# A change to a kernel

A Trainium2 kernel in raw Bass. Each change is traced through the code before it is run; then its result is given, and at the end why.

## The inputs

The reference program's inputs, by name, type and shape:

~~~text
L0_attn_x: float32 [4, 512, 128]
L0_attn_w_qkv: float32 [384, 128]
L0_attn_w_o: float32 [128, 128]
L0_ffn_Wqkv: float32 [6, 128, 3072]
L0_ffn_q_scale: float32 [6, 64]
L0_ffn_k_scale: float32 [6, 64]
L0_ffn_Wo: float32 [6, 1024, 128]
L0_ffn_ln_g: float32 [6, 128]
L0_ffn_ln_b: float32 [6, 128]
L0_ffn_W1: float32 [6, 128, 682]
L0_ffn_b1: float32 [6, 682]
L0_ffn_W2: float32 [6, 341, 128]
L0_ffn_b2: float32 [6, 128]
~~~

## The kernel

This version passes the check below. Parts that the changes do not touch are left out, as marked.

~~~python
from contextlib import ExitStack
import concourse.bass as bass
import numpy as np
from concourse import mybir
F32 = mybir.dt.float32
BF16 = mybir.dt.bfloat16
F32R = mybir.dt.float32r
ALU = mybir.AluOpType
ACT = mybir.ActivationFunctionType
AX_X = mybir.AxisListType.X
P = 128
SEQS, SEQ = 4, 512
TPS = SEQ // P
DEPTH = 6
PASSES = 2
HEADS, DH = 16, 64
INNER = HEADS * DH
HALF = INNER // 2
UH = HEADS // 2
PAIRS = UH // 2
WIN = 32
WPT = P // WIN
KEYS = 2 * WIN
HID = int(P * 4 * 2 / 3)
CHUNKS = [(c, min(P, HID - c)) for c in range(0, HID, P)]
NCH = len(CHUNKS)
UPS = 2 * TPS
UPL = UPS * SEQS
UPP = UPL * DEPTH
QK_SCALE = 8.0
DV = DH + 1
NORM_LIMIT = 1e12
EPS = 1e-5
MASKED = -1e30
ONE, DMA_ONE = 1, 16
BLOCKS = 6
HS = SEQ // 2
MEAN_AT, VAR_AT, SPREAD_AT, GATED_AT, DOWN_AT = 3, 4, 5, 6, 7
TAIL = UPS
def rotary_base():
    half = np.arange(0, DH, 2, dtype=np.float32)
    inv_freq = (1.0 / np.float32(10000.0) ** (half / np.float32(DH))).astype(np.float32)
    t = np.arange(SEQ, dtype=np.float32)
    freqs = t[:, None] * inv_freq[None, :]
    freqs = np.concatenate([freqs, freqs], -1)
    base = (half + 0.4 * DH) / (1.4 * DH)
    power = (t - SEQ // 2) / (WIN // 2)
    scale = base[None, :].astype(np.float64) ** power[:, None]
    scale = np.concatenate([scale, scale], -1)
    cos, sin = np.cos(freqs.astype(np.float64)), np.sin(freqs.astype(np.float64))
    sign = np.where(np.arange(DH) < DH // 2, 1.0, -1.0)
    out = np.empty((2, 2, SEQ, DH))
    for qk, s in enumerate((scale, 1.0 / scale)):
        out[0, qk] = cos * s
        out[1, qk] = sin * s * sign
    out = out.reshape(2, 2, TPS, P, DH).transpose(3, 2, 0, 1, 4)
    return np.ascontiguousarray(out.astype(np.float32))
def score_mask():
    ws, hp, q, first, g, key = np.meshgrid(
        np.arange(2), np.arange(2), np.arange(WIN), np.arange(2), np.arange(2), np.arange(KEYS), indexing="ij")
    prev = key < WIN
    seen = np.where(prev, key >= q, key - WIN <= q)
    seen &= ~((first == 0) & (g == 0) & (ws == 0) & prev)
    return np.where(seen, 0.0, MASKED).reshape(P, 2, 2 * KEYS)
def build(nc, x, w_qkv, w_o, Wqkv, Wo, W1, W2, scales_dram, vecs_dram, rot_dram, mask_dram, ident_dram, out):
    ctx = ExitStack()
    with ctx:
        def sb(name, shape, dt=F32):
            return ctx.enter_context(nc.sbuf_tensor(name, shape, dt))
        def sem(name):
            return ctx.enter_context(nc.semaphore(name))
# ... lines 72 to 75 left out
        minus_half = sb("minus_half", [P, UH * 2])
# ... lines 77 to 92 left out
        xs_hi = [sb(f"xs_hi{i}", [P, SEQ], F32R) for i in range(2)]
        xs_lo = [sb(f"xs_lo{i}", [P, SEQ], F32R) for i in range(2)]
        sq = sb("sq", [P, 2 * UH, DH])
        sq_half = sb("sq_half", [P, 2 * UH, DH // 2])
        rotated = sb("rotated", [P, 4, 2, UH, DH])
        rot_c = [rotated[:, h, :, :, :] for h in range(2)]
        rot_s = [rotated[:, 2 + h, :, :, :] for h in range(2)]
        xtok = rotated[:, 0:2, :, :, :].rearrange("p i a h d -> p (i a h d)").rearrange("p (n d) -> p n d", d=P)
        mac_fd = [rotated[:, s, 0, :, :].rearrange("p h d -> p (h d)") for s in range(SEQS)]
        mac_sq = [rotated[:, s, 1, :, :].rearrange("p h d -> p (h d)") for s in range(SEQS)]
        ss = [sb(f"ss{h}", [P, 2 * UH]) for h in range(2)]
        rn = [sb(f"rn{h}", [P, 2 * UH]) for h in range(2)]
        qt = [sb(f"qt{h}", [P, PAIRS, P]) for h in range(2)]
        kt = [sb(f"kt{h}", [P, PAIRS, WIN + SEQ]) for h in range(2)]
        vn = [sb(f"vn{h}", [P, UH, DV]) for h in range(2)]
# ... lines 108 to 120 left out
        var = sb("var", [P, TPS])
        rstd = sb("rstd", [P, TPS])
# ... lines 123 to 132 left out
        tr0, tr1, s_ps, f_ps = (ctx.enter_context(nc.psum_tensor(n, [P, 512], F32)) for n in ("tr0", "tr1", "s_ps", "f_ps"))
        o_ps = ctx.enter_context(nc.psum_tensor("o_ps", [P, 2, 512], F32))
        qk_ps = ctx.enter_context(nc.psum_tensor("qk_ps", [P, 2, 512], F32))
        wide = [tr0, tr1, f_ps, s_ps]
        gated_banks = [tr0, tr1, f_ps]
        consts_in = sem("consts_in")
        consts_ready = sem("consts_ready")
        zeros_ready = sem("zeros_ready")
# ... lines 141 to 152 left out
        w1_split = sem("w1_split")
        xs_in = sem("xs_in")
        xs_hi_ready = sem("xs_hi_ready")
        xs_split = sem("xs_split")
        qk_ready = sem("qk_ready")
        v_ready = sem("v_ready")
        sq_ready = sem("sq_ready")
        halved = sem("halved")
        ss_ready = sem("ss_ready")
        rot_parts = sem("rot_parts")
        rot_added = sem("rot_added")
        rn_ready = sem("rn_ready")
        qkn_ready = sem("qkn_ready")
# ... lines 166 to 170 left out
        max_ready = sem("max_ready")
        dif_ready = sem("dif_ready")
# ... lines 173 to 180 left out
        rden_ready = sem("rden_ready")
        on_ready = sem("on_ready")
        otp_ready = sem("otp_ready")
        ot_ready = sem("ot_ready")
        y_ready = sem("y_ready")
        y_added = sem("y_added")
# ... lines 187 to 191 left out
        fvar_ready = sem("fvar_ready")
        frstd_ready = sem("frstd_ready")
        frb_ready = sem("frb_ready")
        fn_ready = sem("fn_ready")
        fn_hi_ready = sem("fn_hi_ready")
        fn_split = sem("fn_split")
        gated_ps = sem("gated_ps")
        gate_ready = sem("gate_ready")
        hid_ready = sem("hid_ready")
# ... lines 201 to 219 left out
        def slots(p):
            return range(p * UPP - 2, (p + 1) * UPP + TAIL)
        def live(p, u):
            return p * UPP <= u < (p + 1) * UPP
        def ffn_of(p, n, at):
            it = n // UPS - 1
            return it if n % UPS == at and p * SEQS * DEPTH <= it < (p + 1) * SEQS * DEPTH else None
        def staged_for(p, n, at):
            it = n // UPS + 1
            return it if live(p, n) and n % UPS == at and it < (p + 1) * SEQS * DEPTH else None
        def layer_slot(p, n):
            return (n // UPL, n % UPL) if live(p, n) else (0, -1)
        def layers_done(p, it):
            return max(0, it - SEQS * (p * DEPTH) - SEQS + 1) + p * SEQS * DEPTH
# ... lines 234 to 245 left out
            def load_wo(g):
                sp.wait_ge(y_ready, ONE + UPL * max(0, g - 1))
                sp.dma_start(wo[g % 2][:, :, :, :, :].rearrange("p c g b n -> p (c g b n)"), Wo[g % DEPTH, :, :]).then_inc(wo_in, 16)
            def load_w1(g):
                sp.wait_ge(w1_split, ONE + g)
                sp.dma_start(w1[:, :], W1[g % DEPTH, :, :]).then_inc(w1_in, 16)
# ... lines 252 to 313 left out
            sp.wait_ge(out_done, 16)
        @block.gpsimd
        def _(pool):
            for released in (halved, rn_ready, rot_added, w1_split, frstd_ready):
                pool.sem_inc(released, ONE)
            for h in range(2):
                nc.gpsimd.memset(vtail[h][:, :, :], 0.0).then_inc(zeros_ready, 1)
                nc.gpsimd.memset(kt[h][:, :, :], 0.0).then_inc(zeros_ready, 1)
                nc.gpsimd.memset(vn[h][:, :, DH:DV], 1.0).then_inc(zeros_ready, 1)
            nc.gpsimd.memset(mean_mat[:, :], 1.0 / P).then_inc(zeros_ready, 1)
            nc.gpsimd.memset(minus_half[:, :], -0.5).then_inc(zeros_ready, 1)
            nc.gpsimd.memset(xs[:, 0:1], 0.0).then_inc(zeros_ready, 1)
            nc.gpsimd.memset(fs[:, 0:1], 0.0).then_inc(zeros_ready, 1)
            pool.wait_ge(zeros_ready, 10)
            def split_low(g, b):
                k = g * BLOCKS + b
# ... lines 330 to 333 left out
            def split_w1(g):
                pool.wait_ge(w1_hi_ready, g + 1)
                nc.gpsimd.tensor_tensor(w1_lo[:, :], w1[:, :], w1_hi[:, :], ALU.subtract).then_inc(w1_split, 1)
            def rotary_tables(g, t):
                pool.wait_ge(rot_parts, ONE + UPL * max(0, g - 1))
                pool.wait_ge(vecs_in, 32)
                pool.wait_ge(consts_in, 48)
                nc.gpsimd.tensor_tensor(rot[g % 2][:, t, :, :, :].rearrange("p c a d -> p c (a d)"),
                                        rot_base[:, t, :, :, :].rearrange("p c a d -> p c (a d)"),
                                        scales[:, g % DEPTH, :, :].rearrange("p a d -> p (a d)").unsqueeze(1).to_broadcast([P, 2, 2 * DH]),
                                        ALU.mult).then_inc(rot_ready, 1)
            def half_squares(U):
                pool.wait_ge(sq_ready, ONE + U + 1)
                pool.wait_ge(ss_ready, ONE + U)
                nc.gpsimd.tensor_tensor(sq_half[:, :, :], sq[:, :, 0:DH // 2], sq[:, :, DH // 2:DH], ALU.add).then_inc(halved, 1)
            def add_rotated(U):
                pool.wait_ge(rot_parts, ONE + U + 1)
                h = U % 2
                nc.gpsimd.tensor_tensor(rot_c[h], rot_c[h], rot_s[h], ALU.add).then_inc(rot_added, 1)
            def inverse_norms(U):
                pool.wait_ge(ss_ready, ONE + U + 1)
                pool.wait_ge(qkn_ready, ONE + max(0, U - 1))
                h = U % 2
                nc.gpsimd.tensor_tensor(rn[h][:, :], ss[h][:, :], minus_half[:, :], ALU.pow).then_inc(rn_ready, 1)
            def macaron_std(n):
                s = n % SEQS
                pool.wait_ge(mvar_ready, n + 1)
                nc.gpsimd.tensor_tensor(mac_rstd[:, s, :], mac_var[:, s, :], minus_half[:, 0:TPS], ALU.pow).then_inc(mrstd_ready, 1)
            for t in range(TPS):
                rotary_tables(0, t)
            for b in range(BLOCKS):
                split_low(0, b)
            for p in range(PASSES):
                for s in range(SEQS):
                    macaron_std(2 * p * SEQS + s)
                for n in slots(p):
                    if live(p, n + 2):
                        half_squares(n + 2)
                    g, m = layer_slot(p, n)
                    if m == 9:
                        split_w1(g)
# ... lines 375 to 378 left out
                            rotary_tables(g + 1, (m - 13) // 4)
                    if live(p, n + 2):
                        add_rotated(n + 2)
                        inverse_norms(n + 2)
                    if (it := ffn_of(p, n, VAR_AT)) is not None:
                        pool.wait_ge(fvar_ready, ONE + it + 1)
                        nc.gpsimd.tensor_tensor(rstd[:, :], var[:, :], minus_half[:, 0:TPS], ALU.pow).then_inc(frstd_ready, 1)
                if p == 0:
                    for s in range(SEQS):
                        macaron_std(SEQS + s)
        @block.scalar
        def _(act):
            for released in (sq_ready, qt_ready, kt_ready, prob_ready, pt_ready, vn_ready, ot_ready, fd_ready, fsq_ready,
                             fn_hi_ready, gate_ready):
                act.sem_inc(released, ONE)
            act.wait_ge(consts_in, 48)
            nc.scalar.activation(ident16[:, :], ident[:, :], ACT.Copy).then_inc(consts_ready, 1)
# ... lines 396 to 398 left out
            def macaron_squares(n):
                s = n % SEQS
                act.wait_ge(mcen_ready, n + 1)
                nc.scalar.activation(mac_sq[s], wide[s][:, :], ACT.Square).then_inc(msq_ready, 1)
                nc.scalar.activation(mac_fd[s], wide[s][:, :], ACT.Copy).then_inc(mfd_ready, 1)
            def split_high(g, b):
                k = g * BLOCKS + b
                act.wait_ge(block_in[k % 2], 16 * (k // 2 + 1))
                act.wait_ge(v_ready, ONE + UPL * max(0, g - 1))
                nc.scalar.activation(wqkv_hi[g % 2][:, b * HALF:(b + 1) * HALF], staging[k % 2][:, :], ACT.Copy
                                     ).then_inc(wqkv_hi_ready, 1)
            def split_w1_high(g):
                act.wait_ge(w1_in, 16 * g + 16)
                act.wait_ge(gated_ps, ONE + 2 * NCH * SEQS * g)
                nc.scalar.activation(w1_hi[:, :], w1[:, :], ACT.Copy).then_inc(w1_hi_ready, 1)
            def tokens_high(it):
                act.wait_ge(xs_in, 32 * it + 32)
                act.wait_ge(v_ready, ONE + UPS * max(0, it - 1))
                nc.scalar.activation(xs_hi[it % 2][:, :], xs[:, :], ACT.Copy).then_inc(xs_hi_ready, 1)
            def squares(U):
                act.wait_ge(qk_ready, ONE + U + 1)
                act.wait_ge(halved, ONE + U)
                nc.scalar.activation(sq[:, :, :].rearrange("p a d -> p (a d)"), qk_ps[:, :, :].rearrange("p a n -> p (a n)"),
                                     ACT.Square).then_inc(sq_ready, 1)
            def queries(U):
                act.wait_ge(qtp_ready, ONE + U + 1)
                act.wait_ge(s_ready, ONE + max(0, U - 1))
                nc.scalar.activation(qt[U % 2][:, :, :].rearrange("p a n -> p (a n)"), tr0[:, :], ACT.Copy).then_inc(qt_ready, 1)
            def keys(U):
                act.wait_ge(ktp_ready, ONE + U + 1)
                at = WIN + U // 2 % TPS * P
                nc.scalar.activation(kt[U % 2][:, :, at:at + P], tr1[:, :].rearrange("p (a n) -> p a n", a=PAIRS),
                                     ACT.Copy).then_inc(kt_ready, 1)
            def exps(U):
                act.wait_ge(dif_ready, ONE + U + 1)
                nc.scalar.activation(prob[U % 2][:, :, :], prob[U % 2][:, :, :], ACT.Exp, scale=QK_SCALE).then_inc(prob_ready, 1)
            def values(U):
                TG, h = U // 2, U % 2
                act.wait_ge(v_ready, ONE + U + 1)
                act.wait_ge(vs_in[h], TG * 16 + DMA_ONE)
                act.wait_ge(vtail_in[h], TG * 16 + DMA_ONE)
                act.wait_ge(o_ready, ONE + max(0, U - 1))
                nc.scalar.activation(vn[h][:, :, 0:DH], tr0[:, :].rearrange("p (h d) -> p h d", d=DH), ACT.Copy).then_inc(vn_ready, 1)
            def weights_out(U):
                act.wait_ge(ptp_ready, ONE + U + 1)
                act.wait_ge(o_ready, ONE + max(0, U - 1))
                nc.scalar.activation(pt[U % 2][:, :, :].rearrange("p a n -> p (a n)"), tr1[:, :], ACT.Copy).then_inc(pt_ready, 1)
            def outputs(U):
                act.wait_ge(otp_ready, ONE + U + 1)
                act.wait_ge(y_ready, ONE + max(0, U - 1))
                nc.scalar.activation(ot[U % 2][:, :, :, :, :, :].rearrange("p a b c d q -> p (a b c d q)"), tr0[:, :],
                                     ACT.Copy).then_inc(ot_ready, 1)
            def centred(it):
                act.wait_ge(fcen_ready, ONE + it + 1)
                nc.scalar.activation(fsq[:, :], f_ps[:, :], ACT.Square).then_inc(fsq_ready, 1)
                nc.scalar.activation(fd[:, :], f_ps[:, :], ACT.Copy).then_inc(fd_ready, 1)
            def normed_high(it):
                l = it // SEQS % DEPTH
                act.wait_ge(fn_ready, ONE + it + 1)
                act.wait_ge(gated_ps, ONE + 2 * NCH * it)
                nc.scalar.activation(fn_hi[:, :], fd[:, :], ACT.Identity, bias=vecs[:, l, 1:2]).then_inc(fn_hi_ready, 1)
            def gates(it):
                l = it // SEQS % DEPTH
                for i in range(2 * NCH):
                    j, (_, m) = i // 2, CHUNKS[i // 2]
                    k = 2 * NCH * it + i
                    act.wait_ge(gated_ps, ONE + k + 1)
                    act.wait_ge(hid_ready, ONE + max(0, k - 2))
                    nc.scalar.activation(gate[i % 3][0:m, :], gated_banks[i % 3][0:m, HS:SEQ], ACT.Gelu,
                                         bias=vecs[0:m, l, 3 + NCH + j:4 + NCH + j]).then_inc(gate_ready, 1)
            for b in range(BLOCKS):
                split_high(0, b)
            act.wait_ge(vecs_in, 32)
            for p in range(PASSES):
                for s in range(SEQS):
                    macaron_squares(2 * p * SEQS + s)
                act.wait_ge(zeros_ready, 10)
                tokens_high(p * SEQS * DEPTH)
                for n in slots(p):
                    if live(p, n):
                        queries(n)
                        keys(n)
                    if live(p, n - 1):
                        exps(n - 1)
                    if live(p, n + 2):
                        squares(n + 2)
                    if live(p, n):
                        values(n)
                    if live(p, n - 1):
                        weights_out(n - 1)
                    g, m = layer_slot(p, n)
                    if g + 1 < PASSES * DEPTH and m >= 0 and m % 4 == 2 and m // 4 < BLOCKS:
                        split_high(g + 1, m // 4)
                    if m == 8:
                        split_w1_high(g)
                    if live(p, n - 2):
                        outputs(n - 2)
                    if (it := staged_for(p, n, 1)) is not None:
                        tokens_high(it)
                    if (it := ffn_of(p, n, MEAN_AT)) is not None:
                        centred(it)
                    if (it := ffn_of(p, n, SPREAD_AT)) is not None:
                        normed_high(it)
                    if (it := ffn_of(p, n, GATED_AT)) is not None:
                        gates(it)
                if p == 0:
                    for s in range(SEQS):
                        macaron_squares(SEQS + s)
                    act.wait_ge(tw_ready, 1)
                    nc.scalar.activation(wvT[:, :], tr0[:, 0:P], ACT.Copy)
                    nc.scalar.activation(woT[:, :], tr0[:, P:2 * P], ACT.Copy).then_inc(tw_out, 1)
                    act.wait_ge(vsum_ps, 1)
                    nc.scalar.activation(vsum[:, :], tr1[:, 0:SEQS], ACT.Copy).then_inc(vsum_ready, 1)
# ... lines 512 to 514 left out
                                     ACT.Copy).then_inc(tokens_ready, 1)
        @block.vector
        def _(dve):
            for released in (ss_ready, rot_parts, qkn_ready, max_ready, dif_ready, rden_ready, on_ready, y_added, xs_split,
                             fvar_ready, fn_ready, fn_split, hid_ready, xa_ready):
                dve.sem_inc(released, ONE)
            dve.wait_ge(consts_in, 48)
            dve.wait_ge(zeros_ready, 10)
            nc.vector.tensor_tensor(centre_mat[:, :], ident[:, :], mean_mat[:, :], ALU.subtract).then_inc(consts_ready, 1)
            dve.wait_ge(vecs_in, 32)
            def macaron_variance(n):
# ... lines 526 to 532 left out
            def macaron_ln(n0):
                for s in range(SEQS):
                    macaron_variance(n0 + s)
                for s in range(SEQS):
                    macaron_out(n0 + s)
            def tokens_low(it):
                dve.wait_ge(xs_hi_ready, it + 1)
                nc.vector.tensor_tensor(xs_lo[it % 2][:, :], xs[:, :], xs_hi[it % 2][:, :].bitcast(F32), ALU.subtract
                                        ).then_inc(xs_split, 1)
            def rotate(U):
                h, t, g = U % 2, U // 2 % TPS, U // UPL
                dve.wait_ge(sq_ready, ONE + U + 1)
                dve.wait_ge(ktp_ready, ONE + max(0, U - 1))
                if U % UPL == 0:
                    dve.wait_ge(rot_ready, TPS * (g + 1))
                src = qk_ps[:, :, :].rearrange("p a (h d) -> p a h d", d=DH)
                def part(sin, lo, n):
                    return rot[g % 2][:, t, sin, :, lo:lo + n].unsqueeze(2).to_broadcast([P, 2, UH, n])
                nc.vector.tensor_tensor(rot_c[h], src, part(0, 0, DH), ALU.mult)
                H2 = DH // 2
                dve.wait_ge(rot_added, ONE + max(0, U - 1))
                for lo in (0, H2):
                    to = H2 - lo
                    last = nc.vector.tensor_tensor(rot_s[h][:, :, :, to:to + H2], src[:, :, :, lo:lo + H2], part(1, lo, H2), ALU.mult)
                last.then_inc(rot_parts, 1)
            def square_sums(U):
                dve.wait_ge(halved, ONE + U + 1)
                dve.wait_ge(rn_ready, ONE + max(0, U - 1))
                nc.vector.tensor_reduce(ss[U % 2][:, :], sq_half[:, :, :], AX_X, ALU.add).then_inc(ss_ready, 1)
            def normalise(U):
                h = U % 2
                dve.wait_ge(rot_added, ONE + U + 1)
                dve.wait_ge(rn_ready, ONE + U + 1)
                folded = rot_c[h].rearrange("p a h d -> p (a h) d")
                nc.vector.scalar_tensor_tensor(folded, rn[h][:, :].unsqueeze(2).to_broadcast([P, 2 * UH, DH]), NORM_LIMIT,
                                               folded, ALU.min, ALU.mult).then_inc(qkn_ready, 1)
            def row_maxima(U):
                dve.wait_ge(s_ready, ONE + U + 1)
                nc.vector.tensor_reduce(row_max[U % 2][:, :], s_ps[:, :].rearrange("p (a k) -> p a k", k=KEYS), AX_X, ALU.max
                                        ).then_inc(max_ready, 1)
            def differences(U):
                dve.wait_ge(max_ready, ONE + U + 1)
                dve.wait_ge(ptp_ready, ONE + max(0, U - 1))
                nc.vector.tensor_tensor(prob[U % 2][:, :, :], s_ps[:, :].rearrange("p (a k) -> p a k", k=KEYS),
                                        row_max[U % 2][:, :].unsqueeze(2).to_broadcast([P, 2 * PAIRS, KEYS]), ALU.subtract
                                        ).then_inc(dif_ready, 1)
            def weighed():
                return o_ps[:, :, 0:PAIRS * DV].rearrange("p g (a d) -> p g a d", d=DV)
            def output_norm(U):
                dve.wait_ge(o_ready, ONE + U + 1)
                nc.vector.reciprocal(rden[:, :, :].unsqueeze(3), weighed()[:, :, :, DH:DV]).then_inc(rden_ready, 1)
                dve.wait_ge(rden_ready, ONE + U + 1)
                dve.wait_ge(otp_ready, ONE + max(0, U - 1))
                nc.vector.tensor_tensor(on[U % 2][:, :, :, :], weighed()[:, :, :, 0:DH],
                                        rden[:, :, :].unsqueeze(3).to_broadcast([P, 2, PAIRS, DH]), ALU.mult).then_inc(on_ready, 1)
            def add_output(U):
                dve.wait_ge(y_ready, ONE + U + 1)
                dve.wait_ge(y_added, ONE + U)
                s, t = U // UPS % SEQS, U // 2 % TPS
                cols = xa[:, s, t * P:(t + 1) * P]
                nc.vector.tensor_tensor(cols, tr1[:, 0:P], cols, ALU.add).then_inc(y_added, 1)
            def variance(it):
                dve.wait_ge(fvarp_ready, ONE + it + 1)
                nc.vector.tensor_scalar(var[:, :], f_ps[:, 0:TPS], EPS, None, ALU.add).then_inc(fvar_ready, 1)
            def spread(it):
                l = it // SEQS % DEPTH
                dve.wait_ge(frb_ready, ONE + it + 1)
                nc.vector.scalar_tensor_tensor(fd[:, :], fd[:, :], vecs[:, l, 0:1], f_ps[:, :], ALU.mult, ALU.mult).then_inc(fn_ready, 1)
            def normed_low(it):
                l = it // SEQS % DEPTH
                dve.wait_ge(fn_hi_ready, ONE + it + 1)
                nc.vector.scalar_tensor_tensor(fn_lo[:, :], fd[:, :], vecs[:, l, 1:2], fn_hi[:, :].bitcast(F32), ALU.add, ALU.subtract
                                               ).then_inc(fn_split, 1)
            def hidden(it):
                l = it // SEQS % DEPTH
                for i in range(2 * NCH):
                    j, (_, m) = i // 2, CHUNKS[i // 2]
                    half = slice((i % 2) * HS, (i % 2 + 1) * HS)
                    dve.wait_ge(gate_ready, ONE + 2 * NCH * it + i + 1)
                    nc.vector.scalar_tensor_tensor(hid[j][0:m, half], gated_banks[i % 3][0:m, 0:HS], vecs[0:m, l, 3 + j:4 + j],
                                                   gate[i % 3][0:m, :], ALU.add, ALU.mult).then_inc(hid_ready, 1)
            def add_ffn(it):
                l, s = it // SEQS % DEPTH, it % SEQS
                dve.wait_ge(fy_ready, ONE + it + 1)
                nc.vector.scalar_tensor_tensor(xa[:, s, :], f_ps[:, :], vecs[:, l, 2:3], xa[:, s, :], ALU.add, ALU.add).then_inc(xa_ready, 1)
            for p in range(PASSES):
                if p == 0:
                    dve.wait_ge(x0_ready, SEQS)
                macaron_ln(2 * p * SEQS)
                tokens_low(p * SEQS * DEPTH)
                for n in slots(p):
                    if live(p, n + 2):
                        rotate(n + 2)
                        square_sums(n + 2)
                    if live(p, n + 1):
                        normalise(n + 1)
                    if live(p, n - 2):
                        add_output(n - 2)
                    if live(p, n):
                        row_maxima(n)
                        differences(n)
                    if live(p, n - 1):
                        output_norm(n - 1)
                    if (it := staged_for(p, n, 1)) is not None:
                        tokens_low(it)
                    if (it := ffn_of(p, n, VAR_AT)) is not None:
                        variance(it)
                    if (it := ffn_of(p, n, SPREAD_AT)) is not None:
                        spread(it)
                        normed_low(it)
                    if (it := ffn_of(p, n, GATED_AT)) is not None:
                        hidden(it)
                    if (it := ffn_of(p, n, DOWN_AT)) is not None:
                        add_ffn(it)
                dve.wait_ge(xa_ready, ONE + SEQS * DEPTH * (p + 1))
                for s in range(SEQS):
                    nc.vector.scalar_tensor_tensor(x0[:, s, :], xa[:, s, :], 0.5, x0[:, s, :], ALU.mult, ALU.add
# ... lines 650 to 660 left out
        def _(pe):
# ... lines 662 to 671 left out
            def macaron_ln(n0):
                for s in range(SEQS):
                    pe.wait_ge(x0_ready, SEQS * (n0 // SEQS + 1))
                    nc.tensor.matmul(wide[s][:, :], centre_mat[:, :], x0[:, s, :], start=True, stop=True).then_inc(mcen_ready, 1)
                for s in range(SEQS):
                    pe.wait_ge(mfd_ready, n0 + s + 1)
                    for c in range(TPS):
                        last = nc.tensor.matmul(wide[s][:, c:c + 1], mac_sq[s][:, c * P:(c + 1) * P], mean_mat[:, 0:1],
                                                start=True, stop=True)
                    last.then_inc(mvarp_ready, 1)
                for s in range(SEQS):
                    pe.wait_ge(mrstd_ready, n0 + s + 1)
                    for c in range(TPS):
                        last = nc.tensor.matmul(wide[s][:, c * P:(c + 1) * P], mac_rstd[:, s, c:c + 1].to_broadcast([P, P]),
                                                ident[:, :], start=True, stop=True)
                    last.then_inc(mrb_ready, 1)
            def project(dst, U, part):
                it, h, g, t = U // UPS, U % 2, U // UPL, U // 2 % TPS
                tok = slice(t * P, (t + 1) * P)
                hi, lo = xs_hi[it % 2][:, tok], xs_lo[it % 2][:, tok]
                cols = slice(part * INNER + h * HALF, part * INNER + (h + 1) * HALF)
                nc.tensor.matmul(dst, hi, wqkv_hi[g % 2][:, cols], start=True, stop=False)
                nc.tensor.matmul(dst, hi, wqkv_lo[g % 2][:, cols], start=False, stop=False)
                return nc.tensor.matmul(dst, lo, wqkv_hi[g % 2][:, cols], start=False, stop=True)
            def project_qk(U):
                pe.wait_ge(rot_parts, ONE + U)
                if U % UPS == 0:
                    pe.wait_ge(xs_split, ONE + U // UPS + 1)
                if U % UPL == 0:
                    pe.wait_ge(wqkv_split, BLOCKS * (U // UPL + 1))
                project(qk_ps[:, 0, :], U, 0)
                project(qk_ps[:, 1, :], U, 1).then_inc(qk_ready, 1)
            def project_v(U):
                pe.wait_ge(qt_ready, ONE + U + 1)
                project(tr0[:, :], U, 2).then_inc(v_ready, 1)
            def heads_major(p, U):
                h = U % 2
                pe.wait_ge(qkn_ready, ONE + U + 1)
                if live(p, U - 3):
                    pe.wait_ge(ot_ready, ONE + U - 2)
                else:
                    pe.wait_ge(vn_ready, ONE + U)
                if (it := ffn_of(p, U - 1, GATED_AT)) is not None:
                    pe.wait_ge(hid_ready, ONE + 2 * NCH * (it + 1))
                for a in range(PAIRS):
                    last = nc.tensor.transpose(tr0[:, a * P:(a + 1) * P],
                                               rot_c[h][:, 0, 2 * a:2 * a + 2, :].rearrange("p h d -> p (h d)"), ident[:, :])
                last.then_inc(qtp_ready, 1)
                if live(p, U - 3):
                    pe.wait_ge(y_added, ONE + U - 2)
                else:
                    pe.wait_ge(kt_ready, ONE + U)
                    pe.wait_ge(pt_ready, ONE + max(p * UPP, U - 1))
                for a in range(PAIRS):
                    last = nc.tensor.transpose(tr1[:, a * P:(a + 1) * P],
                                               rot_c[h][:, 1, 2 * a:2 * a + 2, :].rearrange("p h d -> p (h d)"), ident[:, :])
                last.then_inc(ktp_ready, 1)
            def scores(U):
                h, t = U % 2, U // 2 % TPS
                pe.wait_ge(dif_ready, ONE + U)
                nc.tensor.matmul(s_ps[:, :], ident16[:, :], mask[:, min(t, 1), :].unsqueeze(1).to_broadcast([P, PAIRS, 2 * KEYS]),
                                 start=True, stop=False, skip_group_check=True)
# ... lines 734 to 746 left out
            def prob_major(p, U):
                pe.wait_ge(prob_ready, ONE + U + 1)
                if live(p, U + 1):
                    pe.wait_ge(kt_ready, ONE + U + 2)
                else:
                    pe.wait_ge(y_added, ONE + U - 1)
                for a in range(PAIRS):
                    last = nc.tensor.transpose(tr1[:, a * P:(a + 1) * P],
                                               prob[U % 2][:, 2 * a:2 * a + 2, :].rearrange("p g k -> p (g k)"), ident[:, :])
                last.then_inc(ptp_ready, 1)
# ... lines 757 to 809 left out
            def spread(it):
                pe.wait_ge(frstd_ready, ONE + it + 1)
                for c in range(TPS):
                    last = nc.tensor.matmul(f_ps[:, c * P:(c + 1) * P], rstd[:, c:c + 1].to_broadcast([P, P]), ident[:, :],
                                            start=True, stop=True)
                last.then_inc(frb_ready, 1)
            def gated(p, n, it):
                pe.wait_ge(fn_split, ONE + it + 1)
                pe.wait_ge(ot_ready, ONE + min(n - 1, (p + 1) * UPP))
                pe.wait_ge(y_added, ONE + min(n - 1, (p + 1) * UPP))
                pe.wait_ge(w1_split, ONE + it // SEQS + 1)
                for i in range(2 * NCH):
                    c, m = CHUNKS[i // 2]
                    half = slice((i % 2) * HS, (i % 2 + 1) * HS)
                    if i >= 3:
                        pe.wait_ge(hid_ready, ONE + 2 * NCH * it + i - 2)
                    for part in range(2):
                        dst = gated_banks[i % 3][0:m, part * HS:(part + 1) * HS]
                        cols = slice(part * HID + c, part * HID + c + m)
                        nc.tensor.matmul(dst, w1_hi[:, cols], fn_hi[:, half], start=True, stop=False)
                        nc.tensor.matmul(dst, w1_hi[:, cols], fn_lo[:, half], start=False, stop=False)
                        last = nc.tensor.matmul(dst, w1_lo[:, cols], fn_hi[:, half], start=False, stop=True)
                    last.then_inc(gated_ps, 1)
# ... lines 833 to 838 left out
            for p in range(PASSES):
                macaron_ln(2 * p * SEQS)
                pe.wait_ge(mac_ready, 2 * p * SEQS + SEQS)
                for n in slots(p):
                    if live(p, n):
                        heads_major(p, n)
                    if live(p, n + 2):
                        project_qk(n + 2)
                    if live(p, n):
                        project_v(n)
                    if live(p, n - 1):
                        prob_major(p, n - 1)
                    if live(p, n):
# ... lines 852 to 892 left out
def wo_rows_by_pair(w):
    return w.reshape(DEPTH, HEADS // 4, 2, 2, DH, P).transpose(0, 2, 4, 1, 3, 5).reshape(DEPTH, P, -1)
def kernel(**inputs):
# ... lines 896 to 916 left out
    args = [nc.dram_tensor(name, a.shape, mybir.dt.from_np(a.dtype), kind="ExternalInput").ap()
            for name, a in arrays.items()]
    out = nc.dram_tensor("out", (SEQS * SEQ, P), F32, kind="ExternalOutput").ap()
# ... lines 920 to 923 left out
~~~

## The check

Each version is built for the chip and then run in the instruction-level simulator with its race detector on. The run must end, and the outputs must be finite and agree with the reference within bounds. A version can fail by a data race, a semaphore race, a deadlock, NaN or inf, wrong values, a read of memory that it has not written, or a refusal by the build. The simulator fills memory that was never written with NaN and refuses most reads of bytes that still belong to an earlier tile.

## Change 1, to the kernel above

~~~diff
--- before.py
+++ after.py
@@ -29,14 +29,14 @@
 UPP = UPL * DEPTH
 QK_SCALE = 8.0
 DV = DH + 1
-NORM_LIMIT = 1e12
+SQUARE_FLOOR = 1e-24
 EPS = 1e-5
 MASKED = -1e30
 ONE, DMA_ONE = 1, 16
 BLOCKS = 6
 HS = SEQ // 2
-MEAN_AT, VAR_AT, SPREAD_AT, GATED_AT, DOWN_AT = 3, 4, 5, 6, 7
-TAIL = UPS
+MEAN_AT, VAR_AT, SPREAD_AT, NORM_AT, GATED_AT, DOWN_AT, ADD_AT = 3, 4, 5, 6, 7, 8, 9
+TAIL = UPS + 2
 def rotary_base():
     half = np.arange(0, DH, 2, dtype=np.float32)
     inv_freq = (1.0 / np.float32(10000.0) ** (half / np.float32(DH))).astype(np.float32)
@@ -54,7 +54,7 @@
         out[0, qk] = cos * s
         out[1, qk] = sin * s * sign
     out = out.reshape(2, 2, TPS, P, DH).transpose(3, 2, 0, 1, 4)
-    return np.ascontiguousarray(out.astype(np.float32))
+    return np.ascontiguousarray(0.5 * out.astype(np.float32))
 def score_mask():
     ws, hp, q, first, g, key = np.meshgrid(
         np.arange(2), np.arange(2), np.arange(WIN), np.arange(2), np.arange(2), np.arange(KEYS), indexing="ij")
@@ -93,7 +93,6 @@
         xs_hi = [sb(f"xs_hi{i}", [P, SEQ], F32R) for i in range(2)]
         xs_lo = [sb(f"xs_lo{i}", [P, SEQ], F32R) for i in range(2)]
         sq = sb("sq", [P, 2 * UH, DH])
-        sq_half = sb("sq_half", [P, 2 * UH, DH // 2])
         rotated = sb("rotated", [P, 4, 2, UH, DH])
         rot_c = [rotated[:, h, :, :, :] for h in range(2)]
         rot_s = [rotated[:, 2 + h, :, :, :] for h in range(2)]
@@ -101,7 +100,12 @@
         mac_fd = [rotated[:, s, 0, :, :].rearrange("p h d -> p (h d)") for s in range(SEQS)]
         mac_sq = [rotated[:, s, 1, :, :].rearrange("p h d -> p (h d)") for s in range(SEQS)]
         ss = [sb(f"ss{h}", [P, 2 * UH]) for h in range(2)]
-        rn = [sb(f"rn{h}", [P, 2 * UH]) for h in range(2)]
+        ss_raw = sb("ss_raw", [P, 2 * UH])
+        ss_log = sb("ss_log", [P, 2 * UH])
+        guess = [sb(f"guess{h}", [P, 2 * UH]) for h in range(2)]
+        three = sb("three", [P, 2 * UH])
+        residue = sb("residue", [P, 2 * UH])
+        rn = sb("rn", [P, 2 * UH])
         qt = [sb(f"qt{h}", [P, PAIRS, P]) for h in range(2)]
         kt = [sb(f"kt{h}", [P, PAIRS, WIN + SEQ]) for h in range(2)]
         vn = [sb(f"vn{h}", [P, UH, DV]) for h in range(2)]
@@ -134,7 +138,7 @@
         o_ps = ctx.enter_context(nc.psum_tensor("o_ps", [P, 2, 512], F32))
         qk_ps = ctx.enter_context(nc.psum_tensor("qk_ps", [P, 2, 512], F32))
         wide = [tr0, tr1, f_ps, s_ps]
-        gated_banks = [tr0, tr1, f_ps]
+        gated_banks = [f_ps, tr0, tr1]
         consts_in = sem("consts_in")
         consts_ready = sem("consts_ready")
         zeros_ready = sem("zeros_ready")
@@ -157,7 +161,10 @@
         qk_ready = sem("qk_ready")
         v_ready = sem("v_ready")
         sq_ready = sem("sq_ready")
-        halved = sem("halved")
+        summed = sem("summed")
+        logs_ready = sem("logs_ready")
+        guess_ready = sem("guess_ready")
+        newton_step = sem("newton_step")
         ss_ready = sem("ss_ready")
         rot_parts = sem("rot_parts")
         rot_added = sem("rot_added")
@@ -222,8 +229,8 @@
         def live(p, u):
             return p * UPP <= u < (p + 1) * UPP
         def ffn_of(p, n, at):
-            it = n // UPS - 1
-            return it if n % UPS == at and p * SEQS * DEPTH <= it < (p + 1) * SEQS * DEPTH else None
+            it = (n - at) // UPS - 1
+            return it if (n - at) % UPS == 0 and p * SEQS * DEPTH <= it < (p + 1) * SEQS * DEPTH else None
         def staged_for(p, n, at):
             it = n // UPS + 1
             return it if live(p, n) and n % UPS == at and it < (p + 1) * SEQS * DEPTH else None
@@ -314,12 +321,13 @@
             sp.wait_ge(out_done, 16)
         @block.gpsimd
         def _(pool):
-            for released in (halved, rn_ready, rot_added, w1_split, frstd_ready):
+            for released in (rn_ready, rot_added, qkn_ready, w1_split, frstd_ready):
                 pool.sem_inc(released, ONE)
             for h in range(2):
                 nc.gpsimd.memset(vtail[h][:, :, :], 0.0).then_inc(zeros_ready, 1)
                 nc.gpsimd.memset(kt[h][:, :, :], 0.0).then_inc(zeros_ready, 1)
                 nc.gpsimd.memset(vn[h][:, :, DH:DV], 1.0).then_inc(zeros_ready, 1)
+            nc.gpsimd.memset(three[:, :], 3.0)
             nc.gpsimd.memset(mean_mat[:, :], 1.0 / P).then_inc(zeros_ready, 1)
             nc.gpsimd.memset(minus_half[:, :], -0.5).then_inc(zeros_ready, 1)
             nc.gpsimd.memset(xs[:, 0:1], 0.0).then_inc(zeros_ready, 1)
@@ -342,19 +350,28 @@
                                         rot_base[:, t, :, :, :].rearrange("p c a d -> p c (a d)"),
                                         scales[:, g % DEPTH, :, :].rearrange("p a d -> p (a d)").unsqueeze(1).to_broadcast([P, 2, 2 * DH]),
                                         ALU.mult).then_inc(rot_ready, 1)
-            def half_squares(U):
-                pool.wait_ge(sq_ready, ONE + U + 1)
-                pool.wait_ge(ss_ready, ONE + U)
-                nc.gpsimd.tensor_tensor(sq_half[:, :, :], sq[:, :, 0:DH // 2], sq[:, :, DH // 2:DH], ALU.add).then_inc(halved, 1)
             def add_rotated(U):
                 pool.wait_ge(rot_parts, ONE + U + 1)
                 h = U % 2
                 nc.gpsimd.tensor_tensor(rot_c[h], rot_c[h], rot_s[h], ALU.add).then_inc(rot_added, 1)
             def inverse_norms(U):
-                pool.wait_ge(ss_ready, ONE + U + 1)
-                pool.wait_ge(qkn_ready, ONE + max(0, U - 1))
                 h = U % 2
-                nc.gpsimd.tensor_tensor(rn[h][:, :], ss[h][:, :], minus_half[:, :], ALU.pow).then_inc(rn_ready, 1)
+                pool.wait_ge(guess_ready, ONE + U + 1)
+                nc.gpsimd.tensor_tensor(residue[:, :], guess[h][:, :], guess[h][:, :], ALU.mult).then_inc(newton_step, 1)
+                pool.wait_ge(newton_step, 3 * U + 1)
+                nc.gpsimd.tensor_tensor(residue[:, :], residue[:, :], ss[h][:, :], ALU.mult).then_inc(newton_step, 1)
+                pool.wait_ge(newton_step, 3 * U + 2)
+                nc.gpsimd.tensor_tensor(residue[:, :], three[:, :], residue[:, :], ALU.subtract).then_inc(newton_step, 1)
+                pool.wait_ge(newton_step, 3 * U + 3)
+                pool.wait_ge(qkn_ready, ONE + U)
+                nc.gpsimd.tensor_tensor(rn[:, :], guess[h][:, :], residue[:, :], ALU.mult).then_inc(rn_ready, 1)
+            def normalise(U):
+                h = U % 2
+                pool.wait_ge(rn_ready, ONE + U + 1)
+                pool.wait_ge(rot_added, ONE + U + 1)
+                folded = rot_c[h].rearrange("p a h d -> p (a h) d")
+                nc.gpsimd.tensor_tensor(folded, folded, rn[:, :].unsqueeze(2).to_broadcast([P, 2 * UH, DH]), ALU.mult
+                                        ).then_inc(qkn_ready, 1)
             def macaron_std(n):
                 s = n % SEQS
                 pool.wait_ge(mvar_ready, n + 1)
@@ -367,8 +384,12 @@
                 for s in range(SEQS):
                     macaron_std(2 * p * SEQS + s)
                 for n in slots(p):
-                    if live(p, n + 2):
-                        half_squares(n + 2)
+                    if live(p, n + 1):
+                        inverse_norms(n + 1)
+                        normalise(n + 1)
+                    if (it := ffn_of(p, n, VAR_AT + 1)) is not None:
+                        pool.wait_ge(fvar_ready, ONE + it + 1)
+                        nc.gpsimd.tensor_tensor(rstd[:, :], var[:, :], minus_half[:, 0:TPS], ALU.pow).then_inc(frstd_ready, 1)
                     g, m = layer_slot(p, n)
                     if m == 9:
                         split_w1(g)
@@ -379,17 +400,13 @@
                             rotary_tables(g + 1, (m - 13) // 4)
                     if live(p, n + 2):
                         add_rotated(n + 2)
-                        inverse_norms(n + 2)
-                    if (it := ffn_of(p, n, VAR_AT)) is not None:
-                        pool.wait_ge(fvar_ready, ONE + it + 1)
-                        nc.gpsimd.tensor_tensor(rstd[:, :], var[:, :], minus_half[:, 0:TPS], ALU.pow).then_inc(frstd_ready, 1)
                 if p == 0:
                     for s in range(SEQS):
                         macaron_std(SEQS + s)
         @block.scalar
         def _(act):
             for released in (sq_ready, qt_ready, kt_ready, prob_ready, pt_ready, vn_ready, ot_ready, fd_ready, fsq_ready,
-                             fn_hi_ready, gate_ready):
+                             fn_hi_ready, gate_ready, guess_ready):
                 act.sem_inc(released, ONE)
             act.wait_ge(consts_in, 48)
             nc.scalar.activation(ident16[:, :], ident[:, :], ACT.Copy).then_inc(consts_ready, 1)
@@ -417,9 +434,16 @@
                 nc.scalar.activation(xs_hi[it % 2][:, :], xs[:, :], ACT.Copy).then_inc(xs_hi_ready, 1)
             def squares(U):
                 act.wait_ge(qk_ready, ONE + U + 1)
-                act.wait_ge(halved, ONE + U)
+                act.wait_ge(summed, ONE + U)
                 nc.scalar.activation(sq[:, :, :].rearrange("p a d -> p (a d)"), qk_ps[:, :, :].rearrange("p a n -> p (a n)"),
                                      ACT.Square).then_inc(sq_ready, 1)
+            def first_guess(U):
+                h = U % 2
+                act.wait_ge(ss_ready, ONE + U + 1)
+                nc.scalar.activation(ss_log[:, :], ss[h][:, :], ACT.Ln).then_inc(logs_ready, 1)
+                act.wait_ge(logs_ready, U + 1)
+                act.wait_ge(rn_ready, ONE + max(0, U - 1))
+                nc.scalar.activation(guess[h][:, :], ss_log[:, :], ACT.Exp, scale=-0.5).then_inc(guess_ready, 1)
             def queries(U):
                 act.wait_ge(qtp_ready, ONE + U + 1)
                 act.wait_ge(s_ready, ONE + max(0, U - 1))
@@ -469,6 +493,7 @@
             for b in range(BLOCKS):
                 split_high(0, b)
             act.wait_ge(vecs_in, 32)
+            nc.scalar.preload_act_table_set("natural_log_exp_and_others")
             for p in range(PASSES):
                 for s in range(SEQS):
                     macaron_squares(2 * p * SEQS + s)
@@ -477,30 +502,35 @@
                 for n in slots(p):
                     if live(p, n):
                         queries(n)
-                        keys(n)
                     if live(p, n - 1):
                         exps(n - 1)
+                    if live(p, n + 1):
+                        first_guess(n + 1)
+                    if live(p, n):
+                        keys(n)
                     if live(p, n + 2):
                         squares(n + 2)
                     if live(p, n):
                         values(n)
                     if live(p, n - 1):
                         weights_out(n - 1)
+                    if live(p, n - 2):
+                        outputs(n - 2)
                     g, m = layer_slot(p, n)
                     if g + 1 < PASSES * DEPTH and m >= 0 and m % 4 == 2 and m // 4 < BLOCKS:
                         split_high(g + 1, m // 4)
                     if m == 8:
                         split_w1_high(g)
-                    if live(p, n - 2):
-                        outputs(n - 2)
                     if (it := staged_for(p, n, 1)) is not None:
                         tokens_high(it)
                     if (it := ffn_of(p, n, MEAN_AT)) is not None:
                         centred(it)
-                    if (it := ffn_of(p, n, SPREAD_AT)) is not None:
+                    if (it := ffn_of(p, n, NORM_AT)) is not None:
                         normed_high(it)
                     if (it := ffn_of(p, n, GATED_AT)) is not None:
+                        nc.scalar.preload_act_table_set("gelu_and_others")
                         gates(it)
+                        nc.scalar.preload_act_table_set("natural_log_exp_and_others")
                 if p == 0:
                     for s in range(SEQS):
                         macaron_squares(SEQS + s)
@@ -515,7 +545,7 @@
                                      ACT.Copy).then_inc(tokens_ready, 1)
         @block.vector
         def _(dve):
-            for released in (ss_ready, rot_parts, qkn_ready, max_ready, dif_ready, rden_ready, on_ready, y_added, xs_split,
+            for released in (summed, ss_ready, rot_parts, max_ready, dif_ready, rden_ready, on_ready, y_added, xs_split,
                              fvar_ready, fn_ready, fn_split, hid_ready, xa_ready):
                 dve.sem_inc(released, ONE)
             dve.wait_ge(consts_in, 48)
@@ -556,16 +586,13 @@
                     last = nc.vector.tensor_tensor(rot_s[h][:, :, :, to:to + H2], src[:, :, :, lo:lo + H2], part(1, lo, H2), ALU.mult)
                 last.then_inc(rot_parts, 1)
             def square_sums(U):
-                dve.wait_ge(halved, ONE + U + 1)
+                h = U % 2
+                dve.wait_ge(sq_ready, ONE + U + 1)
+                dve.wait_ge(ss_ready, ONE + U)
+                nc.vector.tensor_reduce(ss_raw[:, :], sq[:, :, :], AX_X, ALU.add).then_inc(summed, 1)
+                dve.wait_ge(summed, ONE + U + 1)
                 dve.wait_ge(rn_ready, ONE + max(0, U - 1))
-                nc.vector.tensor_reduce(ss[U % 2][:, :], sq_half[:, :, :], AX_X, ALU.add).then_inc(ss_ready, 1)
-            def normalise(U):
-                h = U % 2
-                dve.wait_ge(rot_added, ONE + U + 1)
-                dve.wait_ge(rn_ready, ONE + U + 1)
-                folded = rot_c[h].rearrange("p a h d -> p (a h) d")
-                nc.vector.scalar_tensor_tensor(folded, rn[h][:, :].unsqueeze(2).to_broadcast([P, 2 * UH, DH]), NORM_LIMIT,
-                                               folded, ALU.min, ALU.mult).then_inc(qkn_ready, 1)
+                nc.vector.tensor_scalar(ss[h][:, :], ss_raw[:, :], SQUARE_FLOOR, None, ALU.max).then_inc(ss_ready, 1)
             def row_maxima(U):
                 dve.wait_ge(s_ready, ONE + U + 1)
                 nc.vector.tensor_reduce(row_max[U % 2][:, :], s_ps[:, :].rearrange("p (a k) -> p a k", k=KEYS), AX_X, ALU.max
@@ -621,29 +648,29 @@
                 macaron_ln(2 * p * SEQS)
                 tokens_low(p * SEQS * DEPTH)
                 for n in slots(p):
+                    if live(p, n - 3):
+                        add_output(n - 3)
+                    if (it := ffn_of(p, n, GATED_AT + 1)) is not None:
+                        hidden(it)
+                    if live(p, n - 2):
+                        output_norm(n - 2)
+                    if (it := staged_for(p, n, 2)) is not None:
+                        tokens_low(it)
+                    if (it := ffn_of(p, n, VAR_AT + 1)) is not None:
+                        variance(it)
+                    if (it := ffn_of(p, n, SPREAD_AT + 1)) is not None:
+                        spread(it)
+                    if (it := ffn_of(p, n, NORM_AT + 1)) is not None:
+                        normed_low(it)
+                    if (it := ffn_of(p, n, ADD_AT)) is not None:
+                        add_ffn(it)
                     if live(p, n + 2):
                         rotate(n + 2)
-                        square_sums(n + 2)
-                    if live(p, n + 1):
-                        normalise(n + 1)
-                    if live(p, n - 2):
-                        add_output(n - 2)
                     if live(p, n):
                         row_maxima(n)
                         differences(n)
-                    if live(p, n - 1):
-                        output_norm(n - 1)
-                    if (it := staged_for(p, n, 1)) is not None:
-                        tokens_low(it)
-                    if (it := ffn_of(p, n, VAR_AT)) is not None:
-                        variance(it)
-                    if (it := ffn_of(p, n, SPREAD_AT)) is not None:
-                        spread(it)
-                        normed_low(it)
-                    if (it := ffn_of(p, n, GATED_AT)) is not None:
-                        hidden(it)
-                    if (it := ffn_of(p, n, DOWN_AT)) is not None:
-                        add_ffn(it)
+                    if live(p, n + 2):
+                        square_sums(n + 2)
                 dve.wait_ge(xa_ready, ONE + SEQS * DEPTH * (p + 1))
                 for s in range(SEQS):
                     nc.vector.scalar_tensor_tensor(x0[:, s, :], xa[:, s, :], 0.5, x0[:, s, :], ALU.mult, ALU.add
@@ -704,7 +731,7 @@
             def project_v(U):
                 pe.wait_ge(qt_ready, ONE + U + 1)
                 project(tr0[:, :], U, 2).then_inc(v_ready, 1)
-            def heads_major(p, U):
+            def query_heads(p, U):
                 h = U % 2
                 pe.wait_ge(qkn_ready, ONE + U + 1)
                 if live(p, U - 3):
@@ -712,16 +739,20 @@
                 else:
                     pe.wait_ge(vn_ready, ONE + U)
                 if (it := ffn_of(p, U - 1, GATED_AT)) is not None:
-                    pe.wait_ge(hid_ready, ONE + 2 * NCH * (it + 1))
+                    pe.wait_ge(hid_ready, ONE + 2 * NCH * it + 5)
                 for a in range(PAIRS):
                     last = nc.tensor.transpose(tr0[:, a * P:(a + 1) * P],
                                                rot_c[h][:, 0, 2 * a:2 * a + 2, :].rearrange("p h d -> p (h d)"), ident[:, :])
                 last.then_inc(qtp_ready, 1)
+            def key_heads(p, U):
+                h = U % 2
                 if live(p, U - 3):
                     pe.wait_ge(y_added, ONE + U - 2)
                 else:
                     pe.wait_ge(kt_ready, ONE + U)
                     pe.wait_ge(pt_ready, ONE + max(p * UPP, U - 1))
+                if (it := ffn_of(p, U - 1, GATED_AT)) is not None:
+                    pe.wait_ge(hid_ready, ONE + 2 * NCH * (it + 1))
                 for a in range(PAIRS):
                     last = nc.tensor.transpose(tr1[:, a * P:(a + 1) * P],
                                                rot_c[h][:, 1, 2 * a:2 * a + 2, :].rearrange("p h d -> p (h d)"), ident[:, :])
@@ -815,12 +846,14 @@
                 last.then_inc(frb_ready, 1)
             def gated(p, n, it):
                 pe.wait_ge(fn_split, ONE + it + 1)
-                pe.wait_ge(ot_ready, ONE + min(n - 1, (p + 1) * UPP))
-                pe.wait_ge(y_added, ONE + min(n - 1, (p + 1) * UPP))
                 pe.wait_ge(w1_split, ONE + it // SEQS + 1)
                 for i in range(2 * NCH):
                     c, m = CHUNKS[i // 2]
                     half = slice((i % 2) * HS, (i % 2 + 1) * HS)
+                    if i == 1:
+                        pe.wait_ge(ot_ready, ONE + min(n - 1, (p + 1) * UPP))
+                    if i == 2:
+                        pe.wait_ge(y_added, ONE + min(n - 1, (p + 1) * UPP))
                     if i >= 3:
                         pe.wait_ge(hid_ready, ONE + 2 * NCH * it + i - 2)
                     for part in range(2):
@@ -840,11 +873,17 @@
                 macaron_ln(2 * p * SEQS)
                 pe.wait_ge(mac_ready, 2 * p * SEQS + SEQS)
                 for n in slots(p):
-                    if live(p, n):
-                        heads_major(p, n)
-                    if live(p, n + 2):
+                    after_gated = (it := ffn_of(p, n - 1, GATED_AT)) is not None
+                    if after_gated and not live(p, n):
+                        pe.wait_ge(hid_ready, ONE + 2 * NCH * (it + 1))
+                    if live(p, n + 2) and after_gated:
                         project_qk(n + 2)
                     if live(p, n):
+                        query_heads(p, n)
+                    if live(p, n + 2) and not after_gated:
+                        project_qk(n + 2)
+                    if live(p, n):
+                        key_heads(p, n)
                         project_v(n)
                     if live(p, n - 1):
                         prob_major(p, n - 1)
~~~

### Trace

1. The hunks, in order:
- Constants: `SQUARE_FLOOR` replaces `NORM_LIMIT`, stages become 3 to 9, `TAIL = UPS + 2`.
- `rotary_base` is halved.
- `sq_half` goes and `rn` becomes single. `ss_raw, ss_log, guess[2], three, residue` arrive.
- `gated_banks = [f_ps, tr0, tr1]`.
- Semaphores: `halved` goes; `summed, logs_ready, guess_ready, newton_step` arrive. `ffn_of` accepts offsets of 8 and more.
- Pool: Newton step, `normalise`, `rstd` at `VAR_AT + 1`, reordered slots.
- ACT: `first_guess`, reordered slots, table preloads.
- - DVE: `square_sums` rewritten, `output_norm(n-2)`, `add_output(n-3)`, the feed-forward stages one or two slots later.
- PE: `heads_major` split in two, waits of `gated` moved into its loop, `project_qk` order depends on `after_gated`.

2. Arithmetic. The guess is exp(-0.5 ln s), residue is 3 - g²s, and rn = g(3 - g²s), twice the Newton result. The halved rotary table restores the factor. At s = 1e-24 the guess is about 1e12 and g²s about 1, all finite in fp32. `sq` holds raw projections, so the halving does not enter s. The values hold.

3. Is `three` ordered before its read? Its memset carries no increment. The memset of `mean_mat` follows on Pool and increments, and `pool.wait_ge(zeros_ready, 10)` still needs all ten (2*3 + 4). By the Trainium skill's GPSIMD page each core takes its own 16 partitions and moves on only after its share of an instruction, and an instruction completes when all eight cores are done. The counted later memset therefore covers `three` on every core.

4. Semaphore bases. `qkn_ready` is released and incremented by Pool, `summed` by DVE, `guess_ready` by ACT. `logs_ready` and `newton_step` start at 0 and are waited at U+1 and 3U+1..3U+3. U=0 gives 1, 2, 3; U=192, the start of pass 1, gives 577. `live(p, n + 1)` visits each U once, so the totals agree. Each of these semaphores has one incrementing engine.

5. Reuse of the small buffers.
- `ss[h]` is rewritten for U after `rn_ready >= ONE+U-1`, which is U-2 finished, its Ln included through guess and Newton.
- `guess[h]` has the same wait.
- `ss_raw` waits `ss_ready >= ONE+U`.
- `sq` waits `summed >= ONE+U`.
- `residue` for U+1 follows `normalise(U)`, which waited for `rn_ready(U)`.
- `rn` waits `qkn_ready >= ONE+U`.

6. `ss_log` is single: can Ln(U) overwrite what Exp(U-1) reads? `first_guess(U)` runs in slot U-1 after `queries(U-1)`, which waits for `qtp_ready`. That needs `qkn_ready(U-1)`, `rn_ready(U-1)` and `guess_ready(U-1)`. Exp(U-1) is complete. At a pass's first unit, the previous pass has drained.

7. Rotated data. `rotate(U)` waits `ktp_ready >= ONE+U-1`. Query transposes precede key transposes on PE, which completes in order, so both reads of U-2 are over. `rot_s[h]` waits `rot_added`. Pool `normalise(U)` waits `rot_added` and `rn_ready`; its operands are in SBUF, legal for Pool. The `[P,16]` broadcast to `[P,16,64]` matches `folded`.

8. First slots. n=-2: project_qk(0), squares(0), rotate(0), square_sums(0), add_rotated(0). n=-1: first_guess(0), inverse_norms(0), normalise(0), then unit 1's projection, squares and rotation. n=0: query_heads(0) finds `qkn_ready` 2; ACT queries(0), then first_guess(1), whose sums came in DVE slot -1; then keys(0). No cycle.

9. Middle slot, n=20. key_heads(20) needs `y_added` 19, add_output(17), which opens DVE slot 20 and wants y(17) of PE slot 19 by ACT's `outputs(n-2)` schedule. output_norm(18) precedes rotate(22), and unit 18's weights were copied in ACT slot 19. first_guess(21) needs square_sums(21), DVE slot 19. The PE bodies of weighing and output are left out, so their own waits stay unseen.

10. Feed-forward, it=0, on slots 11 to 17: mean 11, variances on PE 12, variance and rstd 13, PE spread 13, DVE spread and ACT normed_high 14, normed_low and gated 15, hidden and down 16, add 17. `variance` in slot 13 precedes rotate(15), and Pool's `rstd` precedes add_rotated(15); PE spread in slot 13 can therefore be fed. Attention's last add for it=0 is U=7 in slot 10, before centre in 11.

11. Does `gated` deadlock in slot 15? At i=1 it wants `ot_ready` 15, outputs(13), which ACT issues before `gates`. At i=2 it wants `y_added` 15, add_output(13), first in DVE slot 16. DVE slot 15 needs slot-15 keys, squares and scores, none needing gates. i=3 wants `hid_ready` 2, produced by `hidden`, next on DVE. `gates` uses three buffers and its wait k-2 matches. The exact PE position of `gated` is in left-out lines; the printed counts close without a cycle if it follows the slot's attention, as its waits presume.

12. Banks. `f_ps` holds i=0,3, `tr0` i=1,4, `tr1` i=2,5, with 2*NCH = 6. query_heads(16) waits `hid_ready` ONE+5, i=4 consumed, so tr0 is free. key_heads waits for all six. project_qk(18) beforehand touches only `qk_ps` and waits `rot_parts` 18, rotate(17). i=0 on f_ps is guarded by `fn_split`, after DVE's spread read it. DVE reads a bank only after `gate_ready`, so ACT and DVE do not collide on it.

13. Pass end, UPP=192: it=22 gates in slot 191, and nonlive slot 192 waits all hid values before prob_major(191) writes tr1. it=23 gates in 199 with both caps at 192, adds in 201; the range ends at 202 exclusive. add_output(191) is in slot 194.

14. Weights and tokens. split_w1_high at m=8 waits `gated_ps` ONE+24g; its last gated is m=7. Pool splits at m=9, first use m=15. tokens_low at offset 2 still precedes project_qk of the next sequence in offset 6. load_w2, stage_tokens, centre and down are left out.

15. Table preloads. The Trainium skill's ScalarE page names both sets, one holding exp and ln and one gelu, with cheap functions as filler in every set. Gelu is bracketed by its set. The skill does not say how the preload call itself is built. Space: `sq_half` frees 2048 bytes and the additions take a few hundred.

16. No fault follows from the printed lines. The riskiest new access is the early f_ps and tr0/tr1 reuse around `gated`, closed by `fn_split`, the i==1 and i==2 waits and `hid_ready` ONE + 6it + 5. The forecast is a pass, with the residual doubt in the unseen PE bodies and the preload call.

Verdict before the run: it passes the check (chance of passing: 82 in 100).

### Result

The version passed the check. It also gave the right result on a Trainium2 chip.

## Why change 1 passed

A near version failed with a data race:

~~~text
PsumBankConflict: PSUM bank conflict (core 0): PE WRITE(tr1) and the earlier DVE READ(tr1) both use PSUM bank 1, partitions 0-31, and nothing orders them: the earlier instruction is DVE instruction #2176 and engine PE is only synchronized with DVE instructions through #2173.
[cut]
~~~

From that version to this one:

~~~diff
--- before.py
+++ after.py
@@ -874,5 +874,7 @@
                 pe.wait_ge(mac_ready, 2 * p * SEQS + SEQS)
                 for n in slots(p):
-                    after_gated = ffn_of(p, n - 1, GATED_AT) is not None
+                    after_gated = (it := ffn_of(p, n - 1, GATED_AT)) is not None
+                    if after_gated and not live(p, n):
+                        pe.wait_ge(hid_ready, ONE + 2 * NCH * (it + 1))
                     if live(p, n + 2) and after_gated:
                         project_qk(n + 2)
~~~

The riskiest place is the end of a pass. With `GATED_AT` = 7 and `UPP` = 192, `gated` for it=22 runs in slot 191. Slot 192 has no live unit, so `query_heads` and `key_heads`, with their `hid_ready` waits, are skipped. `prob_major(191)` still writes tr1. Its printed waits are `prob_ready` and `y_added` at `ONE + U - 1`, the latter met by `add_output(189)`, which DVE issues before `hidden(22)` in slot 192. Neither covers the last `hidden` read of tr1, i=5. The line under `if after_gated and not live(p, n):` waits `hid_ready` for all six reads.

The near version lacks only that wait. In it, `gated` at i=5 had waited for i=2 (`ONE + 2 * NCH * it + i - 2`), three `hidden` instructions short, which matches "#2176" against "through #2173". The message names PE WRITE(tr1) and DVE READ(tr1); that they are `prob_major(191)` and `hidden` i=5 is likely. In the old kernel `GATED_AT` was 6, so it=22 ran in slot 190 and live `heads_major(191)` held the wait.

The rule is the PSUM page's and the message's: two engines on one bank and quadrant must be ordered by a semaphore.

The trace in hindsight. The forecast was right. Step 13 decided it: it placed it=22 in slot 191 and found that nonlive slot 192 waits all `hid_ready` values before `prob_major(191)` writes tr1. Step 16 did not rank this wait, naming only the in-pass ones. Step 12 is false in "waits `rot_parts` 18": for U=18 `ONE + U` is 19, which does mean `rotate(17)` finished. The other recounted figures stand. Steps 9, 11 and 14 leaned on left-out PE or loader lines, and step 15 on the unseen preload call; the pass settles that these built and ran correctly, and the chip result was right too.

To carry over. When a change moves a stage to the last slot of its period or to a later slot, check the first slot past the live range: a bank guard held inside a `live` branch disappears there while a trailing stage such as `prob_major` still writes the bank.
